# A change to a kernel

A Trainium2 kernel in raw Bass. Each change is traced through the code before it is run; then its result is given, and at the end why.

## The inputs

From the reference program:

~~~python
kernel_name = 'mk_flamingo_gated_d1_seqx_r8_d8fb70'
~~~

The reference program's inputs, by name, type and shape:

~~~text
x: float32 [8, 256, 128]
ctx_1024: float32 [8, 1601, 128]
g_xattn: float32 [1]
g_ffn: float32 [1]
L0_xattn_Wq: float32 [128, 128]
L0_xattn_Wkv: float32 [16, 128]
L0_xattn_Wc: float32 [128, 128]
L0_ffn_router_w: float32 [32, 128]
L0_ffn_router_bias: float32 [32]
L0_ffn_gate_w: float32 [32, 128, 128]
L0_ffn_up_w: float32 [32, 128, 128]
L0_ffn_down_w: float32 [32, 128, 128]
L0_ffn_sgate_w: float32 [512, 128]
L0_ffn_sup_w: float32 [512, 128]
L0_ffn_sdown_w: float32 [128, 512]
~~~

## The kernel

This version passes the check below. Parts that the changes do not touch are left out, as marked.

~~~python
import concourse.bass as bass
from concourse import mybir
from contextlib import ExitStack
F32, BF16, F16, U32 = mybir.dt.float32, mybir.dt.bfloat16, mybir.dt.float16, mybir.dt.uint32
ALU, ACT, AX = mybir.AluOpType, mybir.ActivationFunctionType, mybir.AxisListType
B, L, D, M = 8, 256, 128, 1601
H, DH = 16, 8
LT = L // 128
CHUNK = [401, 400, 400, 400]
CSTART = [0, 401, 801, 1201]
NSTACK = 48
EPS = 1e-5
NT = B * L // 128
E, K, HID = 32, 4, 128
SHC = 4
NDENSE = NT * K
ITEMS = NDENSE + E
PAIRS = ITEMS // 2
TABLE = E + NT + NT + 1 + NDENSE + 128 + 128
STAGES = 5
class Count:
    def __init__(self, per, const):
        self.per, self.const = per, const
    def __mul__(self, k):
        return Count(self.per * k, self.const * k)
    def __add__(self, k):
        return Count(self.per, self.const + k)
    def __sub__(self, k):
        return self + -k
class Step:
    def __init__(self, it, c):
        self.it, self.c = it, c
    def on(self, stage):
        return 0 <= self.c - stage < B if self.it is None else True
    def b(self, stage):
        return Count(2, self.c - stage)
    def half(self, stage):
        return Count(1, (self.c - stage) // 2)
    def par(self, stage):
        return (self.c - stage) % 2
    def value(self, count):
        if self.it is None:
            return count.const
        return self.it * count.per + count.const
    def wait(self, eng, sem, count):
        if self.it is None and count.const <= 0:
            return
        assert count.const > 0, (sem, count.const)
        eng.wait_ge(sem, self.value(count))
def build(nc, x, ctx_rows, ctx_t, wq_t, wk_rep, wv_t, wc_t, kmask, g_xattn, g_ffn, table, router_t, router_bias,
          gate_up_t, down_t, sgate_t, sup_t, sdown_t, out):
    ctx = ExitStack()
    with ctx:
        def sb(name, shape, dt=F32):
            return ctx.enter_context(nc.sbuf_tensor(name, shape, dt))
        def ps(name, shape, dt=F32):
            return ctx.enter_context(nc.psum_tensor(name, shape, dt))
        def sem(name):
            return ctx.enter_context(nc.semaphore(name))
        def sem2(name):
            return [sem(name + "0"), sem(name + "1")]
        q_scr = nc.dram_tensor("q_scr", (B, 3, DH, H, L), BF16).ap()
        att_scr = nc.dram_tensor("att_scr", (B, 4, 16, 1024), F32).ap()
        x2_scr = nc.dram_tensor("x2_scr", (B * L, D), F32).ap()
        y_scr = nc.dram_tensor("y_scr", (ITEMS, 128, D), F32).ap()
        ident = sb("ident", [128, 128])
# ... lines 67 to 124 left out
        at = 0
# ... lines 126 to 146 left out
        item_i = sb("item_i", [128, 2], U32)
        item_row = sb("item_row", [1, 2 * 128], U32)
# ... lines 149 to 152 left out
        xs_t = stacks[:, :].bitcast(F32)
        shared = wide[:, 0:2048].rearrange("p (t d) -> p t d", d=D)
        gathered = wide[:, 2048:4096].rearrange("p (b g d) -> p b g d", b=4, g=4)
        back = wide[:, 4096:6144].rearrange("p (b k d) -> p b k d", b=4, k=K)
        sel = back.rearrange("p b k d -> p (b k d)").rearrange("p (t k e) -> p t k e", t=NT, k=K)
        x_item = flat_probs[:, 0:512].rearrange("p (b w n) -> p b w n", b=2, w=2)
# ... lines 159 to 170 left out
        lg = ps("lg", [128, 2, 512])
        pv = ps("pv", [128, 512])
        misc = ps("misc", [128, 512])
# ... lines 174 to 192 left out
        NL, NA, NK_, NS_, NO = 6, 8, 4, 3, 4
        def passed(eng, st):
            if st.it is not None:
                eng.sem_inc(waits_passed, 1)
        class Chain:
            def __init__(self, eng, st, sm, stage, per):
                self.eng, self.st, self.sm, self.base, self.per, self.n = eng, st, sm, st.b(stage) * per, per, 0
            def link(self, ins, wait=True):
                self.n += 1
                ins.then_inc(self.sm, 1)
                if wait:
                    self.wait()
            def wait(self):
                self.st.wait(self.eng, self.sm, self.base + self.n)
                passed(self.eng, self.st)
            def end(self):
                assert self.n == self.per, self.n
        def dram_batch(ap, st, stage):
            return ap[bass.ds(st.value(st.b(stage)), 1)]
        def load_ctx(sp, st, stage):
            p = st.par(stage)
            st.wait(sp, score_done, st.b(stage) * 8 - 8)
            passed(sp, st)
            sp.dma_start(ctx_sb[:, p], dram_batch(ctx_t, st, stage).rearrange("o d m -> (o d) m")).then_inc(ctx_loaded[p], 16)
# ... lines 217 to 265 left out
        def pool_step(pool, st):
# ... lines 267 to 279 left out
            if st.on(1):
                for t in range(LT):
# ... lines 282 to 284 left out
                    nc.gpsimd.indirect_dma_start(
                        out=mem[:, t], out_offset=None, in_=ctx_rows,
                        in_offset=bass.IndirectOffsetOnAxis(ap=row_at[:, t], axis=0)).then_inc(mem_gathered[t], 16)
            if st.on(4):
                st.wait(pool, var2_ready, st.b(4) + 1)
                nc.gpsimd.tensor_tensor(rstd2[:, :], var_eps2[:, :], expo[:, :], ALU.pow).then_inc(rstd2_ready, 1)
            if st.on(0):
                p = st.par(0)
                st.wait(pool, q_ready, st.b(0) + 1)
                if st.it is None:
                    st.wait(pool, q_written[1 - p], Count(0, 48 * ((st.c + 1) // 2)) if p == 1 else Count(0, 48 * (st.c // 2)))
                else:
                    st.wait(pool, q_written[1 - p], (st.half(0) + p) * 48)
# ... lines 298 to 307 left out
        def score_tile(pe, st, t):
            p = st.par(1)
            for c, (at, n) in enumerate(zip(CSTART, CHUNK)):
                if t == 0:
                    st.wait(pe, max_reduced, st.b(3) * 16 + 12 + c + 1) if st.it is not None or st.c >= 3 else None
                    if st.it is None and st.c < 3:
                        st.wait(pe, score_copied, st.b(1) * 8 - 3 + c)
# ... lines 315 to 318 left out
                nc.tensor.matmul(ring[:, c, 0:n], q_t[:, p, 128 * t:128 * t + 128], ctx_sb[:, p, at:at + n],
                                 start=True, stop=True).then_inc(score_done, 1)
        def max_fill(pe, st, n):
            p = st.par(2)
# ... lines 323 to 342 left out
        def exp_fill(pe, st, n):
            p = st.par(3)
            c, j = n // 2, n % 2
            st.wait(pe, exp_done, st.b(3) * 16 + n - 1)
            nc.tensor.matmul(lg[:, n % 2], k_exp[:, p, 128 * j:128 * j + 128], q_exp[:, p, 512 * c:512 * c + 512],
                             start=True, stop=True).then_inc(exp_mm, 1)
        def pv_round(pe, st, r):
            p = st.par(3)
            st.wait(pe, kv_kept, st.b(3) * 2 + 2)
            st.wait(pe, exp_done, st.b(3) * 16 + 8 * r + 8)
            st.wait(pe, pv_copied, st.b(3) * 2 + r)
            for j in range(LT):
                for g in range(4):
                    c = 4 * r + g
                    last = nc.tensor.matmul(pv[32 * g:32 * g + 32], v_aug[:, p, j], probs[:, j, 512 * c:512 * c + 512],
                                            start=(j == 0), stop=(j == LT - 1))
            last.then_inc(pv_done, 1)
        def pe_step(pe, st):
# ... lines 361 to 370 left out
            if st.on(0):
                st.wait(pe, xn_ready, st.b(0) * LT + LT)
                st.wait(pe, shift_ready, st.b(3) * 2 + 2) if st.on(3) else None
                for t in range(LT):
                    last = nc.tensor.transpose(misc[:, 128 * t:128 * t + 128], xn[:, t], ident[:, :])
# ... lines 376 to 384 left out
            if st.on(0):
                st.wait(pe, xn_t_ready, st.b(0) + 1)
                nc.tensor.matmul(misc[:, 0:L], wq_sb[:, :], xn_t[:, :], start=True, stop=True).then_inc(q_done, 1)
            if st.on(3):
                p = st.par(3)
# ... lines 390 to 449 left out
        def copy_scores(act, st, t):
            if t == 0:
                st.wait(act, argmax_read, st.b(1) * LT - 1)
            else:
                st.wait(act, argmax_read, st.b(1) * LT)
            for c, (at, n) in enumerate(zip(CSTART, CHUNK)):
                st.wait(act, score_done, st.b(1) * 8 + 4 * t + c + 1)
                nc.scalar.copy(score_sb[:, t, at:at + n], ring[:, c, 0:n]).then_inc(score_copied, 1)
        def exp_tile(act, st, n):
            c, j = n // 2, n % 2
            st.wait(act, exp_mm, st.b(3) * 16 + n + 1)
            if n % 8 == 0:
                st.wait(act, pv_done, st.b(3) * 2 + n // 8 - 1)
            nc.scalar.activation(probs[:, j, 512 * c:512 * c + 512], lg[:, n % 2], ACT.Exp,
                                 scale=DH ** -0.5).then_inc(exp_done, 1)
        def act_step(act, st):
            if st.on(1):
                copy_scores(act, st, 0)
            if st.on(0):
                st.wait(act, xn_t_done, st.b(0) + 1)
                st.wait(act, q_done, st.b(0))
                nc.scalar.copy(xn_t[:, :], misc[:, 0:L]).then_inc(xn_t_ready, 1)
            if st.on(1):
                copy_scores(act, st, 1)
            if st.on(0):
# ... lines 475 to 477 left out
                st.wait(act, q_split, st.b(0) * 4 - 4)
                nc.scalar.copy(q_t[:, p], misc[:, 0:L]).then_inc(q_ready, 1)
            if st.on(3):
                for n in range(12):
                    exp_tile(act, st, n)
                st.wait(act, pv_done, st.b(3) * 2 + 1)
                st.wait(act, att_written, st.b(3) * 64)
                nc.scalar.copy(att_raw[:, 0], pv[:, :]).then_inc(pv_copied, 1)
            if st.on(4):
                st.wait(act, x2_t_done, st.b(4) + 1)
                nc.scalar.copy(x2_t[:, :], misc[:, 0:L]).then_inc(x2_t_ready, 1)
                nc.scalar.copy(x2_all[:, bass.ds(st.value(st.b(4) * L), L)], misc[:, 0:L]).then_inc(x2_t_ready, 1)
            if st.on(1):
                st.wait(act, mem_t_done, st.b(1) + 1)
                st.wait(act, kv_done, st.b(1))
                nc.scalar.copy(mem_t[:, :], misc[:, 0:L]).then_inc(mem_t_ready, 1)
            if st.on(3):
                for n in range(12, 16):
                    exp_tile(act, st, n)
            if st.on(3):
                st.wait(act, pv_done, st.b(3) * 2 + 2)
                nc.scalar.copy(att_raw[:, 1], pv[:, :]).then_inc(pv_copied, 1)
        def argmax_tile(dve, st, t, ch):
            st.wait(dve, score_copied, st.b(1) * 8 + 4 * t + 4)
            passed(dve, st)
            ch.link(nc.vector.max(top8[:, t], score_sb[:, t]))
            nc.vector.max_index(top_at[:, t], top8[:, t], score_sb[:, t]).then_inc(argmax_read, 1)
            st.wait(dve, argmax_read, st.b(1) * LT + t + 1)
            st.wait(dve, mem_gathered[t], st.b(1) * 16)
            passed(dve, st)
            nc.vector.tensor_tensor(row_at[:, t], top_at[:, t, 0:1], row_base[:, :], ALU.add).then_inc(row_ready, 1)
        def reduce_max(dve, st, n):
            p = st.par(2)
            t, hp = n // 8, n % 8
            st.wait(dve, max_done, st.b(2) * 16 + n + 1)
            nc.vector.tensor_reduce(row_max[:, p, t, 2 * hp:2 * hp + 2], ring[:, n % 4].rearrange("p (w m) -> p w m", w=2),
                                    AX.X, ALU.max).then_inc(max_reduced, 1)
        def dve_step(dve, st):
            if st.on(3):
                p = st.par(3)
                st.wait(dve, max_reduced, st.b(3) * 16 + 16)
                st.wait(dve, shift_t_done, st.b(3))
                nc.vector.tensor_scalar(neg_max[:, :], row_max[:, p], -1.0, None, ALU.mult).then_inc(neg_ready, 1)
            if st.on(0):
                p = st.par(0)
                ch = Chain(dve, st, dve_ln, 0, 2 * LT)
                xb = x_in[:, bass.ds(st.value(st.b(0) * LT), LT)]
                for t in range(LT):
                    ch.link(nc.vector.bn_stats(stats[:, t], xb[:, t]), wait=False)
                ch.wait()
                for t in range(LT):
                    ch.link(nc.vector.bn_aggr(mean_var[:, t], stats[:, t]), wait=False)
                ch.wait()
                ch.end()
                nc.vector.tensor_scalar(var_eps[:, :], mean_var[:, :, 1], EPS, None, ALU.add).then_inc(var_ready, 1)
                st.wait(dve, rstd_ready, st.b(0) + 1)
                st.wait(dve, xn_t_done, st.b(0))
# ... lines 535 to 537 left out
            if st.on(3):
                st.wait(dve, shift_t_done, st.b(3) + 1)
                st.wait(dve, shift_loaded, st.b(3) * 32)
                nc.vector.tensor_copy(shift_hi[:, :], misc[0:H, 0:L]).then_inc(shift_ready, 1)
                st.wait(dve, shift_ready, st.b(3) * 2 + 1)
                nc.vector.tensor_tensor(shift_lo[:, :], misc[0:H, 0:L], shift_hi[:, :], ALU.subtract).then_inc(shift_ready, 1)
            if st.on(1):
                argmax_ch = Chain(dve, st, dve_argmax, 1, LT)
# ... lines 546 to 555 left out
            if st.on(1):
                argmax_tile(dve, st, 1, argmax_ch)
                argmax_ch.end()
                st.wait(dve, row_ready, st.b(1) * LT + LT)
                nc.vector.tensor_scalar(row_base[:, :], row_base[:, :], float(M), None, ALU.add).then_inc(row_base_set, 1)
                st.wait(dve, row_base_set, st.b(1) + 2)
            for n in range(4, 16):
                if st.on(2):
                    reduce_max(dve, st, n)
                if n == 8 and st.on(4):
# ... lines 566 to 573 left out
                    for t in range(LT):
                        ch.link(nc.vector.bn_stats(stats2[:, t], xb[:, t]), wait=False)
                    ch.wait()
                    for t in range(LT):
                        ch.link(nc.vector.bn_aggr(mean_var2[:, t], stats2[:, t]), wait=False)
                    ch.wait()
                    ch.end()
                    nc.vector.tensor_scalar(var_eps2[:, :], mean_var2[:, :, 1], EPS, None, ALU.add).then_inc(var2_ready, 1)
                if n == 11 and st.on(4):
                    st.wait(dve, rstd2_ready, st.b(4) + 1)
# ... lines 584 to 592 left out
            if st.on(1):
# ... lines 594 to 597 left out
                st.wait(dve, kv_kept, st.b(1) * 2 - 2)
                nc.vector.tensor_copy(v_raw[:, p], misc[:, L:L + LT * DH].rearrange("p (j v) -> p j v", v=DH)).then_inc(v_ready, 1)
                ch.link(nc.vector.tensor_copy(k_work[:, 0], keys))
                ch.link(nc.vector.scalar_tensor_tensor(k_rest[:, :], k_work[:, 0], kmask_sb[:, 0:1], keys, ALU.mult, ALU.add))
# ... lines 602 to 604 left out
                nc.vector.scalar_tensor_tensor(k_max[:, p], k_work[:, 1], kmask_sb[:, 1:2], k_rest[:, :],
                                               ALU.mult, ALU.add).then_inc(k_ready, 1)
        def run(nc_engine, eng, step):
            for c in range(STAGES - 1):
                step(eng, Step(None, c))
            with eng.Fori(0, (B - STAGES + 1) // 2) as it:
                for u in range(2):
                    step(eng, Step(it, STAGES - 1 + u))
            for c in range(B, B + STAGES - 1):
                step(eng, Step(None, c))
        routed = sem("routed")
        exp_ready, mask_ready, rank_done, onehots_ready, slot_done = (
            sem("exp_ready"), sem("mask_ready"), sem("rank_done"), sem("onehots_ready"), sem("slot_done"))
        slot_ready, items_ready, items_loaded, pos_ready = sem("slot_ready"), sem("items_ready"), sem("items_loaded"), sem("pos_ready")
        sh_done, sh_silu, sh_hid, sh_out, sh_copied = sem("sh_done"), sem("sh_silu"), sem("sh_hid"), sem("sh_out"), sem("sh_copied")
        rows_gathered = [sem(f"rows_gathered{i}") for i in range(4)]
        xs_done, xs_copied = sem("xs_done"), sem("xs_copied")
        item_x, gu_done, silu_done, hid_ready = sem("item_x"), sem("gu_done"), sem("silu_done"), sem("hid_ready")
        hid_t_done, hid_t_ready, y_done, y_copied = sem("hid_t_done"), sem("hid_t_ready"), sem("y_done"), sem("y_copied")
        y_stored = [sem("y_stored0"), sem("y_stored1")]
        back_gathered = [sem(f"back_gathered{i}") for i in range(4)]
        mixed, result_ready, out_stored = sem("mixed"), sem("result_ready"), [sem(f"out_stored{i}") for i in range(4)]
        pad_zeroed = sem("pad_zeroed")
        token_named, pos_named = sem("token_named"), sem("pos_named")
        def bc(ap, axis, shape):
            return ap.unsqueeze(axis).broadcast_to(shape)
        def softmax_and_top(dve):
            n = [0]
            def step(ins):
                n[0] += 1
                ins.then_inc(routed, 1)
                dve.wait_ge(routed, n[0])
            top1, total, inv, four, inv4 = (small[:, i] for i in range(5))
            ex = onehot.rearrange("p t k e -> p (t k e)")[:, 0:NT * E].rearrange("p (t e) -> p t e", e=E)
            dve.wait_ge(logit_ready, B)
            step(nc.vector.tensor_reduce(top1, logits[:, :], AX.X, ALU.max))
            step(nc.vector.tensor_tensor(logits[:, :], logits[:, :], bc(top1, 2, [128, NT, E]), ALU.subtract))
            dve.wait_ge(exp_ready, 1)
# ... lines 643 to 645 left out
            for t in range(NT):
                ins = nc.vector.max(top_p[:, t], logits[:, t])
            step(ins)
            for t in range(NT):
# ... lines 650 to 671 left out
            def positions(base):
                step(nc.vector.tensor_tensor(ranks[:, :], lg[:, 0].rearrange("p (t e) -> p t e", e=E), bc(base, 1, [128, NT, E]), ALU.add))
                step(nc.vector.tensor_tensor(sel, onehot, bc(ranks[:, :], 2, [128, NT, K, E]), ALU.mult))
                step(nc.vector.tensor_reduce(pos[:, :], sel, AX.X, ALU.add))
# ... lines 676 to 680 left out
            for t in range(NT):
                for k in range(K):
                    nc.vector.tensor_scalar(onehot_g[:, t * K + k], rows_f16[:, 128:128 + NDENSE], pos_g[:, t, k:k + 1],
                                            token_no[:, t:t + 1], ALU.is_equal, ALU.mult)
                    nc.vector.tensor_scalar(onehot_r[:, t * K + k], rows_f16[:, 0:128], pos_r[:, t, k:k + 1],
                                            None, ALU.is_equal).then_inc(onehots_ready, 1)
            ended, no_e, g, at_tile, at_start, off = (item[:, c:c + 1] for c in range(6))
            cmp, hot = counts[:, 8], counts[:, 9]
# ... lines 689 to 699 left out
            step(nc.vector.tensor_copy(item_i[:, 0:1], no_e))
            nc.vector.tensor_copy(item_i[:, 1:2], off).then_inc(items_ready, 1)
            dve.wait_ge(slot_done, 1)
            nc.vector.tensor_copy(slot_token[:, :], misc[:, 0:NDENSE]).then_inc(slot_ready, 1)
            step(nc.vector.tensor_scalar(row_base_e, tile_at, 128.0, None, ALU.mult))
            positions(row_base_e)
# ... lines 706 to 719 left out
        def pe_shared(pe, n):
            for c in range(SHC):
                b = 2 * (c % 2)
                if isinstance(n, int):
                    if 4 * n + c >= 2:
                        pe.wait_ge(sh_hid, 4 * n + c - 1)
                else:
                    pe.wait_ge(sh_hid, n * 4 + (c - 1))
                xs = x2_all[:, bass.ds(n * 512, 512)]
                nc.tensor.matmul(ring[:, b], sgate_sb[:, c], xs, start=True, stop=True)
                nc.tensor.matmul(ring[:, b + 1], sup_sb[:, c], xs, start=True, stop=True).then_inc(sh_done, 1)
            pe.wait_ge(sh_hid, n * 4 + 4)
            if not isinstance(n, int) or n:
                pe.wait_ge(sh_copied, n)
            for t in range(4):
                for c in range(SHC):
                    last = nc.tensor.matmul(pv[:, 128 * t:128 * t + 128], hid_s[:, c, 128 * t:128 * t + 128], sdown_sb[:, c],
                                            start=(c == 0), stop=(c == SHC - 1))
            last.then_inc(sh_out, 1)
        def act_shared(act, n):
            for c in range(SHC):
                act.wait_ge(sh_done, n * 4 + (c + 1))
                if isinstance(n, int):
                    if 4 * n + c >= 2:
                        act.wait_ge(sh_hid, 4 * n + c - 1)
                else:
                    act.wait_ge(sh_hid, n * 4 + (c - 1))
                nc.scalar.activation(silu_s[:, c % 2], ring[:, 2 * (c % 2)], ACT.Silu).then_inc(sh_silu, 1)
            act.wait_ge(sh_out, n + 1)
            nc.scalar.copy(shared.rearrange("p t d -> p (t d)")[:, bass.ds(n * 512, 512)], pv[:, :]).then_inc(sh_copied, 1)
        def dve_shared(dve, n):
            for c in range(SHC):
                dve.wait_ge(sh_silu, n * 4 + (c + 1))
                if (not isinstance(n, int) or n) and c == 0:
                    dve.wait_ge(sh_out, n)
                nc.vector.tensor_tensor(hid_s[:, c], silu_s[:, c % 2], ring[:, 2 * (c % 2) + 1], ALU.mult).then_inc(sh_hid, 1)
        def pe_xs(pe, n, u, first):
            pe.wait_ge(rows_gathered[u], (n - u) * 16 + 64)
            if not first or u >= 2:
                pe.wait_ge(xs_copied, n - 1)
            for g in range(4):
                last = nc.tensor.transpose(lg[:, u % 2, 128 * g:128 * g + 128], gathered[:, u, g], ident[:, :])
            last.then_inc(xs_done, 1)
        def act_xs(act, n, u):
            act.wait_ge(xs_done, n + 1)
            nc.scalar.copy(xs_t[:, bass.ds(n * 512, 512)], lg[:, u % 2]).then_inc(xs_copied, 1)
        def pool_rows(pool, n, u, first):
            if not first:
                pool.wait_ge(xs_done, n - 3)
                pool.sem_inc(waits_passed, 1)
            nc.gpsimd.tensor_copy(token_now[:, u], slot_token[:, bass.ds(n * 4, 4)]).then_inc(token_named, 1)
            pool.wait_ge(token_named, n + 1)
            if not first:
                pool.sem_inc(waits_passed, 1)
            for g in range(4):
                nc.gpsimd.indirect_dma_start(
                    out=gathered[:, u, g], out_offset=None, in_=x2_scr,
                    in_offset=bass.IndirectOffsetOnAxis(ap=token_now[:, u, g:g + 1], axis=0)).then_inc(rows_gathered[u], 16)
        def item_value(eng, q, w, c, top):
            return eng.value_load(item_row[0:1, bass.ds(q * 4 + (2 * w + c), 1)], min_val=0, max_val=top)
        def pe_gate_up(pe, q, b, first):
            pe.wait_ge(item_x, q + 1)
            if not first:
                pe.wait_ge(hid_ready, q - 1)
            for w in range(2):
                e = item_value(pe, q, w, 0, E - 1)
                last = nc.tensor.matmul(ring[:, b, 256 * w:256 * w + 256], x_item[:, b, w], gu_sb[:, bass.ds(e, 1)].rearrange("p o n -> p (o n)"),
                                        start=True, stop=True)
            last.then_inc(gu_done, 1)
        def pe_transpose_hid(pe, q, b, first):
            pe.wait_ge(hid_ready, q + 1)
            if not first:
                pe.wait_ge(hid_t_ready, q - 1)
            for w in range(2):
                last = nc.tensor.transpose(ring[:, 2 + b, 128 * w:128 * w + 128], hid[:, b, w], ident[:, :])
            last.then_inc(hid_t_done, 1)
        def pe_down(pe, q, b, first):
            pe.wait_ge(hid_t_ready, q + 1)
            if not first:
                pe.wait_ge(y_copied, q - 1)
            for w in range(2):
                e = item_value(pe, q, w, 0, E - 1)
                last = nc.tensor.matmul(lg[:, b, 128 * w:128 * w + 128], hid_t[:, b, w], down_sb[:, bass.ds(e, 1)].rearrange("p o n -> p (o n)"),
                                        start=True, stop=True)
            last.then_inc(y_done, 1)
        def dve_item_x(dve, q, b, first):
            if not first:
                dve.wait_ge(gu_done, q - 1)
            for w in range(2):
                off = item_value(dve, q, w, 1, NDENSE * 128)
                last = nc.vector.tensor_copy(x_item[:, b, w], xs_t[:, bass.ds(off, 128)])
            last.then_inc(item_x, 1)
        def dve_hid(dve, q, b, first):
            dve.wait_ge(silu_done, q + 1)
            if not first:
                dve.wait_ge(hid_t_done, q - 1)
            nc.vector.tensor_tensor(hid[:, b], silu_e[:, b], ring[:, b].rearrange("p (w c n) -> p w c n", w=2, c=2)[:, :, 1],
                                    ALU.mult).then_inc(hid_ready, 1)
        def act_silu(act, q, b, first):
            act.wait_ge(gu_done, q + 1)
            if not first:
                act.wait_ge(hid_ready, q - 1)
            nc.scalar.activation(silu_e[:, b], ring[:, b].rearrange("p (w c n) -> p w c n", w=2, c=2)[:, :, 0],
                                 ACT.Silu).then_inc(silu_done, 1)
        def act_hid_t(act, q, b, first):
            act.wait_ge(hid_t_done, q + 1)
            if not first:
                act.wait_ge(y_done, q - 1)
            nc.scalar.copy(hid_t[:, b].rearrange("p w n -> p (w n)"), ring[:, 2 + b, 0:256]).then_inc(hid_t_ready, 1)
        def act_y(act, q, b, first):
            act.wait_ge(y_done, q + 1)
            if not first:
                act.wait_ge(y_stored[b], q * 8 - 8 * b)
            nc.scalar.copy(y_sb[:, b].rearrange("p w n -> p (w n)"), lg[:, b, 0:256]).then_inc(y_copied, 1)
        def sp_y(sp, q, b):
            sp.wait_ge(y_copied, q + 1)
            if not isinstance(q, int):
                sp.sem_inc(waits_passed, 1)
            sp.dma_start(y_scr[bass.ds(q * 2, 2)].rearrange("w p d -> p w d"), y_sb[:, b]).then_inc(y_stored[b], 16)
        def pairs(eng, parts):
            deepest = max(lag for _, lag in parts)
            head = 2 + deepest + deepest % 2
            for s in range(head):
                for f, lag in parts:
                    if s - lag >= 0:
                        f(eng, s - lag, (s - lag) % 2, s - lag < 2)
            with eng.Fori(0, (PAIRS - head) // 2) as it:
                for u in range(2):
                    for f, lag in parts:
                        f(eng, it * 2 + (head + u - lag), (head + u - lag) % 2, False)
            for s in range(PAIRS, PAIRS + deepest):
                for f, lag in parts:
                    if s - lag < PAIRS:
                        f(eng, s - lag, (s - lag) % 2, False)
        def pool_back(pool, n, u, first):
            if not first:
                pool.wait_ge(mixed, n * 4 - 12)
                pool.sem_inc(waits_passed, 1)
            nc.gpsimd.tensor_copy(pos_now[:, u], pos_i[:, 0].rearrange("p t k -> p (t k)")[:, bass.ds(n * K, K)]).then_inc(pos_named, 1)
            pool.wait_ge(pos_named, n + 1)
            if not first:
                pool.sem_inc(waits_passed, 1)
            for k in range(K):
                nc.gpsimd.indirect_dma_start(
                    out=back[:, u, k], out_offset=None, in_=y_scr.rearrange("g p d -> (g p) d"),
                    in_offset=bass.IndirectOffsetOnAxis(ap=pos_now[:, u, k:k + 1], axis=0)).then_inc(back_gathered[u], 16)
        def dve_mix(dve, n, u, first):
            dve.wait_ge(back_gathered[u], (n - u) * 16 + 64)
            if not first:
                dve.wait_ge(out_stored[u], (n - u) * 4)
            for k in range(K):
                acc = shared[:, bass.ds(n, 1)] if k == 0 else mix[:, u].unsqueeze(1)
                nc.vector.scalar_tensor_tensor(mix[:, u].unsqueeze(1), back[:, u, k].unsqueeze(1),
                                               weight[:, bass.ds(n, 1), k:k + 1].rearrange("p a b -> p (a b)"),
                                               acc, ALU.mult, ALU.add).then_inc(mixed, 1)
                dve.wait_ge(mixed, n * 4 + (k + 1))
            nc.vector.scalar_tensor_tensor(result[:, u].unsqueeze(1), mix[:, u].unsqueeze(1), tgf[:, :],
                                           x_in[:, bass.ds(n, 1)], ALU.mult, ALU.add).then_inc(result_ready, 1)
        def sp_out(sp, n, u):
            sp.wait_ge(result_ready, n + 1)
            if not isinstance(n, int):
                sp.sem_inc(waits_passed, 1)
            sp.dma_start(out.rearrange("b (t p) d -> p (b t) d", p=128)[:, bass.ds(n, 1)].rearrange("p o d -> p (o d)"),
                         result[:, u]).then_inc(out_stored[u], 16)
        def quads(eng, f, first_arg=True):
            for u in range(4):
                f(eng, u, u, True) if first_arg else f(eng, u, u)
            with eng.Fori(1, NT // 4) as it:
                for u in range(4):
                    f(eng, it * 4 + u, u, False) if first_arg else f(eng, it * 4 + u, u)
        block = ctx.enter_context(nc.Block())
        @block.sync
        def _(sp):
            for dst, src in ((wq_sb, wq_t), (wkr_sb, wk_rep), (wv_sb, wv_t), (wc_sb, wc_t), (kmask_sb, kmask),
                             (router_sb, router_t)):
                sp.dma_start(dst[:, :], src).then_inc(consts_loaded, 16)
            for dst, src in ((gx, g_xattn), (gf, g_ffn), (bias_sb, router_bias)):
                sp.dma_start(dst[:, :], src.rearrange("(o a) -> o a", o=1).broadcast_to([128, dst.shape[1]])).then_inc(consts_loaded, 16)
            for b in range(B):
                sp.dma_start(x_in[:, b * LT:(b + 1) * LT], x[b].rearrange("(t p) d -> p t d", p=128)).then_inc(x_loaded, 16)
            run(nc.sync, sp, sp_step)
            sp.wait_ge(items_ready, 1)
            sp.dma_start(item_row[:, :], item_i[:, :]).then_inc(items_loaded, 16)
            pairs(sp, [(lambda e, q, b, first: sp_y(e, q, b), 0)])
            quads(sp, sp_out, False)
            for b in range(2):
                sp.wait_ge(y_stored[b], 16 * PAIRS // 2)
            sp.wait_ge(x2_stored, 16 * B + 1)
            for u in range(4):
                sp.wait_ge(out_stored[u], 16 * NT // 4)
        @block.gpsimd
        def _(pool):
            nc.gpsimd.memset(ident[:, :], 0.0).then_inc(ident_ready, 1)
            pool.wait_ge(ident_ready, 1)
            nc.gpsimd.affine_select(out=ident[:, :], in_=ident[:, :], compare_op=ALU.not_equal, fill=1.0, base=0,
                                    pattern=[[-1, 128]], channel_multiplier=1).then_inc(ident_ready, 1)
            nc.gpsimd.memset(expo[:, :], -0.5).then_inc(presets, 1)
            nc.gpsimd.memset(k_exp[:, :], 1.0).then_inc(presets, 1)
            nc.gpsimd.memset(v_aug[:, :], 0.0).then_inc(presets, 1)
            pool.wait_ge(presets, 3)
            nc.gpsimd.memset(v_aug[:, :, :, DH:16], 1.0).then_inc(presets, 1)
            nc.gpsimd.memset(xs_t[:, NDENSE * 128:NDENSE * 128 + 128], 0.0).then_inc(pad_zeroed, 1)
            pool.wait_ge(presets, 4)
            run(nc.gpsimd, pool, pool_step)
            pool.wait_ge(x2_stored, 16 * B + 1)
            pool.wait_ge(slot_ready, 1)
            quads(pool, pool_rows)
            pool.wait_ge(pos_ready, 1)
            for b in range(2):
                pool.wait_ge(y_stored[b], 16 * PAIRS // 2)
            quads(pool, pool_back)
        @block.scalar
        def _(act):
            act.dma_start(tab[:, :], table).then_inc(ffn_loaded, 16)
            act.dma_start(sgate_sb[:, :], sgate_t.rearrange("d (c h) -> d c h", c=SHC)).then_inc(ffn_loaded, 16)
            act.dma_start(sup_sb[:, :], sup_t.rearrange("d (c h) -> d c h", c=SHC)).then_inc(ffn_loaded, 16)
            act.dma_start(sdown_sb[:, :], sdown_t.rearrange("(c h) d -> h c d", c=SHC)).then_inc(ffn_loaded, 16)
            act.dma_start(gu_sb[:, :], gate_up_t).then_inc(ffn_loaded, 16)
            act.dma_start(down_sb[:, :], down_t).then_inc(ffn_loaded, 16)
            act.wait_ge(consts_loaded, 144)
            nc.scalar.activation(tgx[:, :], gx[:, :], ACT.Tanh).then_inc(tanh_ready, 1)
            nc.scalar.activation(tgf[:, :], gf[:, :], ACT.Tanh).then_inc(tanh_ready, 1)
            run(nc.scalar, act, act_step)
            act.wait_ge(routed, 2)
            nc.scalar.activation(logits[:, :], logits[:, :], ACT.Exp).then_inc(exp_ready, 1)
            act_shared(act, 0)
            with act.Fori(1, NT // 4) as it:
                act_shared(act, it)
            for u in range(4):
                act_xs(act, u, u)
            with act.Fori(1, NDENSE // 16) as it:
                for u in range(4):
                    act_xs(act, it * 4 + u, u)
            pairs(act, [(act_y, 2), (act_hid_t, 1), (act_silu, 0)])
        @block.tensor
        def _(pe):
            pe.wait_ge(ident_ready, 2)
            pe.wait_ge(presets, 4)
            pe.wait_ge(consts_loaded, 144)
            run(nc.tensor, pe, pe_step)
            pe_route(pe)
            pe.wait_ge(ffn_loaded, 96)
            pe_shared(pe, 0)
            with pe.Fori(1, NT // 4) as it:
                pe_shared(pe, it)
            for u in range(4):
                pe_xs(pe, u, u, True)
            with pe.Fori(1, NDENSE // 16) as it:
                for u in range(4):
                    pe_xs(pe, it * 4 + u, u, False)
            pe.wait_ge(items_loaded, 16)
            pe.wait_ge(xs_copied, NDENSE // 4)
            pairs(pe, [(pe_down, 2), (pe_transpose_hid, 1), (pe_gate_up, 0)])
        @block.vector
        def _(dve):
            nc.vector.memset(row_base[:, :], 0).then_inc(row_base_set, 1)
            nc.vector.memset(x2[:, :], 0.0).then_inc(x2_stored, 1)
            nc.vector.memset(ones_bf[:, :], 1.0)
            dve.wait_ge(ffn_loaded, 96)
            nc.vector.tensor_copy(tri_bf[:, :], triangle)
            nc.vector.tensor_copy(rows_f16[:, 0:128], row_no)
            nc.vector.tensor_copy(rows_f16[:, 128:128 + NDENSE], dense_no)
            dve.wait_ge(row_base_set, 1)
            dve.wait_ge(consts_loaded, 144)
            dve.wait_ge(tanh_ready, 2)
            dve.wait_ge(x_loaded, B * 16)
            run(nc.vector, dve, dve_step)
            softmax_and_top(dve)
            dve_shared(dve, 0)
            with dve.Fori(1, NT // 4) as it:
                dve_shared(dve, it)
            dve.wait_ge(xs_copied, NDENSE // 4)
            dve.wait_ge(pad_zeroed, 1)
            dve.wait_ge(items_loaded, 16)
            pairs(dve, [(dve_item_x, 0), (dve_hid, 0)])
            dve.wait_ge(sh_copied, NT // 4)
            quads(dve, dve_mix)
def kernel(**inp):
    import numpy as np
    import concourse.bacc as bacc
    from concourse.bass_utils import run_bass_kernel_spmd
    f = {k: np.ascontiguousarray(v) for k, v in inp.items()}
    ctx_in = f["ctx_1024"]
    wkv = f["L0_xattn_Wkv"]
    order = [8 * (8 * r + 2 * j + w) + dd for j in range(4) for dd in range(DH) for r in range(2) for w in range(2)]
    mask = np.zeros((NSTACK, 2), np.float32)
    mask[24:, 0] = -1.0
    mask[40:, 1] = -1.0
    part = np.arange(128, dtype=np.float32)[:, None]
    def row(n, scale=1):
        return np.tile(np.arange(n, dtype=np.float32) * scale, (128, 1))
    table = np.concatenate([row(E), row(NT, 128), row(NT, 128) + part, part, row(NDENSE), row(128),
                            np.triu(np.ones((128, 128), np.float32), 1)], 1)
    gate, up, down = (f["L0_ffn_" + n] for n in ("gate_w", "up_w", "down_w"))
    arrays = {
        "x": f["x"], "ctx_rows": ctx_in.reshape(B * M, D), "ctx_t": ctx_in.transpose(0, 2, 1), "wq_t": f["L0_xattn_Wq"].T,
        "wk_rep": np.tile(wkv[0:DH].T, (1, 6)), "wv_t": wkv[DH:].T, "wc_t": f["L0_xattn_Wc"].T[order],
        "kmask": mask, "g_xattn": f["g_xattn"], "g_ffn": f["g_ffn"], "table": table,
        "router_t": f["L0_ffn_router_w"].T, "router_bias": f["L0_ffn_router_bias"],
        "gate_up_t": np.concatenate([gate, up], 1).transpose(2, 0, 1), "down_t": down.transpose(2, 0, 1),
        "sgate_t": f["L0_ffn_sgate_w"].T, "sup_t": f["L0_ffn_sup_w"].T, "sdown_t": f["L0_ffn_sdown_w"].T,
    }
    arrays = {k: np.ascontiguousarray(v) for k, v in arrays.items()}
    nc = bacc.Bacc("TRN2", target_bir_lowering=False, num_devices=1)
    args = [nc.dram_tensor("in_" + k, v.shape, mybir.dt.from_np(v.dtype), kind="ExternalInput").ap() for k, v in arrays.items()]
    out = nc.dram_tensor("out", (B, L, D), F32, kind="ExternalOutput").ap()
    build(nc, *args, out)
    r = run_bass_kernel_spmd(nc, [{"in_" + k: v for k, v in arrays.items()}], core_ids=[0])
    return r.results[0]["out"]
~~~

## The check

Each version is built for the chip and then run in the instruction-level simulator with its race detector on. The run must end, and the outputs must be finite and agree with the reference within bounds. A version can fail by a data race, a semaphore race, a deadlock, NaN or inf, wrong values, a read of memory that it has not written, or a refusal by the build. The simulator fills memory that was never written with NaN and refuses most reads of bytes that still belong to an earlier tile.

## Change 1, to the kernel above

~~~diff
--- before.py
+++ after.py
@@ -625,6 +625,7 @@
         back_gathered = [sem(f"back_gathered{i}") for i in range(4)]
         mixed, result_ready, out_stored = sem("mixed"), sem("result_ready"), [sem(f"out_stored{i}") for i in range(4)]
         pad_zeroed = sem("pad_zeroed")
+        xs_bank = [pv, misc]
         token_named, pos_named = sem("token_named"), sem("pos_named")
         def bc(ap, axis, shape):
             return ap.unsqueeze(axis).broadcast_to(shape)
@@ -754,18 +755,18 @@
                     dve.wait_ge(sh_out, n)
                 nc.vector.tensor_tensor(hid_s[:, c], silu_s[:, c % 2], ring[:, 2 * (c % 2) + 1], ALU.mult).then_inc(sh_hid, 1)
         def pe_xs(pe, n, u, first):
-            pe.wait_ge(rows_gathered[u], (n - u) * 16 + 64)
-            if not first or u >= 2:
+            pe.wait_ge(rows_gathered[u], (n - u) * 32 + 64)
+            if not first:
                 pe.wait_ge(xs_copied, n - 1)
             for g in range(4):
-                last = nc.tensor.transpose(lg[:, u % 2, 128 * g:128 * g + 128], gathered[:, u, g], ident[:, :])
+                last = nc.tensor.transpose(xs_bank[u][:, 128 * g:128 * g + 128], gathered[:, u, g], ident[:, :])
             last.then_inc(xs_done, 1)
-        def act_xs(act, n, u):
+        def act_xs(act, n, u, first):
             act.wait_ge(xs_done, n + 1)
-            nc.scalar.copy(xs_t[:, bass.ds(n * 512, 512)], lg[:, u % 2]).then_inc(xs_copied, 1)
+            nc.scalar.copy(xs_t[:, bass.ds(n * 512, 512)], xs_bank[u][:, :]).then_inc(xs_copied, 1)
         def pool_rows(pool, n, u, first):
             if not first:
-                pool.wait_ge(xs_done, n - 3)
+                pool.wait_ge(xs_done, n - 1)
                 pool.sem_inc(waits_passed, 1)
             nc.gpsimd.tensor_copy(token_now[:, u], slot_token[:, bass.ds(n * 4, 4)]).then_inc(token_named, 1)
             pool.wait_ge(token_named, n + 1)
@@ -775,82 +776,103 @@
                 nc.gpsimd.indirect_dma_start(
                     out=gathered[:, u, g], out_offset=None, in_=x2_scr,
                     in_offset=bass.IndirectOffsetOnAxis(ap=token_now[:, u, g:g + 1], axis=0)).then_inc(rows_gathered[u], 16)
-        def item_value(eng, q, w, c, top):
-            return eng.value_load(item_row[0:1, bass.ds(q * 4 + (2 * w + c), 1)], min_val=0, max_val=top)
-        def pe_gate_up(pe, q, b, first):
+        def item_values(engine, at, n, c, top):
+            _, values = nc.values_load_multi_w_load_instructions(
+                item_row[0:1, bass.ds(at + 128 * c, n)], engines=[engine], min_val=0, max_val=top,
+                skip_runtime_bounds_check_because="VectorE has clamped them to the table's range")
+            return values
+        def pe_gate_up(pe, q, b, first, experts):
             pe.wait_ge(item_x, q + 1)
             if not first:
                 pe.wait_ge(hid_ready, q - 1)
             for w in range(2):
-                e = item_value(pe, q, w, 0, E - 1)
+                e = experts[w]
                 last = nc.tensor.matmul(ring[:, b, 256 * w:256 * w + 256], x_item[:, b, w], gu_sb[:, bass.ds(e, 1)].rearrange("p o n -> p (o n)"),
                                         start=True, stop=True)
             last.then_inc(gu_done, 1)
-        def pe_transpose_hid(pe, q, b, first):
+        def pe_transpose_hid(pe, q, b, first, experts):
             pe.wait_ge(hid_ready, q + 1)
             if not first:
                 pe.wait_ge(hid_t_ready, q - 1)
             for w in range(2):
                 last = nc.tensor.transpose(ring[:, 2 + b, 128 * w:128 * w + 128], hid[:, b, w], ident[:, :])
             last.then_inc(hid_t_done, 1)
-        def pe_down(pe, q, b, first):
+        def pe_down(pe, q, b, first, experts):
             pe.wait_ge(hid_t_ready, q + 1)
             if not first:
                 pe.wait_ge(y_copied, q - 1)
             for w in range(2):
-                e = item_value(pe, q, w, 0, E - 1)
+                e = experts[w]
                 last = nc.tensor.matmul(lg[:, b, 128 * w:128 * w + 128], hid_t[:, b, w], down_sb[:, bass.ds(e, 1)].rearrange("p o n -> p (o n)"),
                                         start=True, stop=True)
             last.then_inc(y_done, 1)
-        def dve_item_x(dve, q, b, first):
+        def dve_item_x(dve, q, b, first, rows):
             if not first:
                 dve.wait_ge(gu_done, q - 1)
             for w in range(2):
-                off = item_value(dve, q, w, 1, NDENSE * 128)
-                last = nc.vector.tensor_copy(x_item[:, b, w], xs_t[:, bass.ds(off, 128)])
+                last = nc.vector.tensor_copy(x_item[:, b, w], xs_t[:, bass.ds(rows[w], 128)])
             last.then_inc(item_x, 1)
-        def dve_hid(dve, q, b, first):
+        def dve_hid(dve, q, b, first, _):
             dve.wait_ge(silu_done, q + 1)
             if not first:
                 dve.wait_ge(hid_t_done, q - 1)
             nc.vector.tensor_tensor(hid[:, b], silu_e[:, b], ring[:, b].rearrange("p (w c n) -> p w c n", w=2, c=2)[:, :, 1],
                                     ALU.mult).then_inc(hid_ready, 1)
-        def act_silu(act, q, b, first):
+        def act_silu(act, q, b, first, _):
             act.wait_ge(gu_done, q + 1)
             if not first:
                 act.wait_ge(hid_ready, q - 1)
             nc.scalar.activation(silu_e[:, b], ring[:, b].rearrange("p (w c n) -> p w c n", w=2, c=2)[:, :, 0],
                                  ACT.Silu).then_inc(silu_done, 1)
-        def act_hid_t(act, q, b, first):
+        def act_hid_t(act, q, b, first, _):
             act.wait_ge(hid_t_done, q + 1)
             if not first:
                 act.wait_ge(y_done, q - 1)
             nc.scalar.copy(hid_t[:, b].rearrange("p w n -> p (w n)"), ring[:, 2 + b, 0:256]).then_inc(hid_t_ready, 1)
-        def act_y(act, q, b, first):
+        def act_y(act, q, b, first, _):
             act.wait_ge(y_done, q + 1)
             if not first:
                 act.wait_ge(y_stored[b], q * 8 - 8 * b)
             nc.scalar.copy(y_sb[:, b].rearrange("p w n -> p (w n)"), lg[:, b, 0:256]).then_inc(y_copied, 1)
-        def sp_y(sp, q, b):
+        def sp_y(sp, q, b, first, _):
             sp.wait_ge(y_copied, q + 1)
             if not isinstance(q, int):
                 sp.sem_inc(waits_passed, 1)
             sp.dma_start(y_scr[bass.ds(q * 2, 2)].rearrange("w p d -> p w d"), y_sb[:, b]).then_inc(y_stored[b], 16)
-        def pairs(eng, parts):
-            deepest = max(lag for _, lag in parts)
-            head = 2 + deepest + deepest % 2
-            for s in range(head):
-                for f, lag in parts:
-                    if s - lag >= 0:
-                        f(eng, s - lag, (s - lag) % 2, s - lag < 2)
-            with eng.Fori(0, (PAIRS - head) // 2) as it:
-                for u in range(2):
+        def run_items(eng, parts, engine=None, column=0, top=0, group=None, chase=False):
+            back = max(lag for _, lag in parts)
+            def turn(j, groups, wait):
+                start, peeled = (0, True) if isinstance(j, int) and j == 0 else (2 * back, False)
+                values = item_values(engine, j * 8 - start, 8 + start, column, top) if engine else None
+                for s in range(4):
+                    if wait:
+                        eng.wait_ge(xs_copied, j * 2 + (s // 2 + 1))
                     for f, lag in parts:
-                        f(eng, it * 2 + (head + u - lag), (head + u - lag) % 2, False)
-            for s in range(PAIRS, PAIRS + deepest):
-                for f, lag in parts:
-                    if s - lag < PAIRS:
-                        f(eng, s - lag, (s - lag) % 2, False)
+                        if peeled and s < lag:
+                            continue
+                        at = start + 2 * (s - lag)
+                        f(eng, j * 4 + (s - lag), (s - lag) % 2, peeled and s - lag < 2, values[at:at + 2] if engine else None)
+                    if groups and s % 2:
+                        group(eng, j * 2 + (2 + s // 2), s // 2, False)
+            if group:
+                group(eng, 0, 0, True)
+                group(eng, 1, 1, True)
+            turn(0, group, chase)
+            last_group_turn = (NDENSE // 4 - 2) // 2
+            last_chase_turn = NDENSE // 8
+            split = last_group_turn if group else last_chase_turn if chase else PAIRS // 4
+            with eng.Fori(1, split) as j:
+                turn(j, group, chase)
+            if split < PAIRS // 4:
+                with eng.Fori(split, PAIRS // 4) as j:
+                    turn(j, None, False)
+            if back:
+                values = item_values(engine, ITEMS - 2 * back, 2 * back, column, top) if engine else None
+                for s in range(back):
+                    for f, lag in parts:
+                        if s < lag:
+                            at = 2 * back + 2 * (s - lag)
+                            f(eng, PAIRS + s - lag, (s - lag) % 2, False, values[at:at + 2] if engine else None)
         def pool_back(pool, n, u, first):
             if not first:
                 pool.wait_ge(mixed, n * 4 - 12)
@@ -899,8 +921,9 @@
                 sp.dma_start(x_in[:, b * LT:(b + 1) * LT], x[b].rearrange("(t p) d -> p t d", p=128)).then_inc(x_loaded, 16)
             run(nc.sync, sp, sp_step)
             sp.wait_ge(items_ready, 1)
-            sp.dma_start(item_row[:, :], item_i[:, :]).then_inc(items_loaded, 16)
-            pairs(sp, [(lambda e, q, b, first: sp_y(e, q, b), 0)])
+            sp.dma_start(item_row[0:1, 0:128], item_i[:, 0:1]).then_inc(items_loaded, 16)
+            sp.dma_start(item_row[0:1, 128:256], item_i[:, 1:2]).then_inc(items_loaded, 16)
+            run_items(sp, [(sp_y, 0)])
             quads(sp, sp_out, False)
             for b in range(2):
                 sp.wait_ge(y_stored[b], 16 * PAIRS // 2)
@@ -923,7 +946,11 @@
             run(nc.gpsimd, pool, pool_step)
             pool.wait_ge(x2_stored, 16 * B + 1)
             pool.wait_ge(slot_ready, 1)
-            quads(pool, pool_rows)
+            for u in range(2):
+                pool_rows(pool, u, u, True)
+            with pool.Fori(1, NDENSE // 8) as it:
+                for u in range(2):
+                    pool_rows(pool, it * 2 + u, u, False)
             pool.wait_ge(pos_ready, 1)
             for b in range(2):
                 pool.wait_ge(y_stored[b], 16 * PAIRS // 2)
@@ -945,12 +972,7 @@
             act_shared(act, 0)
             with act.Fori(1, NT // 4) as it:
                 act_shared(act, it)
-            for u in range(4):
-                act_xs(act, u, u)
-            with act.Fori(1, NDENSE // 16) as it:
-                for u in range(4):
-                    act_xs(act, it * 4 + u, u)
-            pairs(act, [(act_y, 2), (act_hid_t, 1), (act_silu, 0)])
+            run_items(act, [(act_silu, 0), (act_hid_t, 1), (act_y, 2)], group=act_xs)
         @block.tensor
         def _(pe):
             pe.wait_ge(ident_ready, 2)
@@ -962,14 +984,8 @@
             pe_shared(pe, 0)
             with pe.Fori(1, NT // 4) as it:
                 pe_shared(pe, it)
-            for u in range(4):
-                pe_xs(pe, u, u, True)
-            with pe.Fori(1, NDENSE // 16) as it:
-                for u in range(4):
-                    pe_xs(pe, it * 4 + u, u, False)
-            pe.wait_ge(items_loaded, 16)
-            pe.wait_ge(xs_copied, NDENSE // 4)
-            pairs(pe, [(pe_down, 2), (pe_transpose_hid, 1), (pe_gate_up, 0)])
+            pe.wait_ge(items_loaded, 32)
+            run_items(pe, [(pe_gate_up, 0), (pe_transpose_hid, 1), (pe_down, 2)], mybir.EngineType.PE, 0, E - 1, group=pe_xs)
         @block.vector
         def _(dve):
             nc.vector.memset(row_base[:, :], 0).then_inc(row_base_set, 1)
@@ -988,10 +1004,9 @@
             dve_shared(dve, 0)
             with dve.Fori(1, NT // 4) as it:
                 dve_shared(dve, it)
-            dve.wait_ge(xs_copied, NDENSE // 4)
             dve.wait_ge(pad_zeroed, 1)
-            dve.wait_ge(items_loaded, 16)
-            pairs(dve, [(dve_item_x, 0), (dve_hid, 0)])
+            dve.wait_ge(items_loaded, 32)
+            run_items(dve, [(dve_hid, 2), (dve_item_x, 0)], mybir.EngineType.DVE, 1, NDENSE * 128, chase=True)
             dve.wait_ge(sh_copied, NT // 4)
             quads(dve, dve_mix)
 def kernel(**inp):
~~~

### Trace

1. Diff, in order.
- `xs_bank = [pv, misc]`: new names for two PSUM banks.
- `pe_xs`: transposes go to `xs_bank[u]` instead of `lg[:, u % 2]`. The gather wait becomes `(n - u) * 32 + 64`, and the `xs_copied` wait only applies when not first.
- `act_xs`: reads `xs_bank[u]`.
- `pool_rows`: `xs_done` wait is `n - 1`, two slots.
- `item_value` becomes `item_values`: loads many registers at once; column at `128 * c`.
- Item parts take a values argument; `dve_item_x` uses `rows[w]`.
- `pairs` becomes `run_items`, with groups interleaved and an optional chase wait.
- SP: two DMAs fill `item_row`; `items_loaded` reaches 32.
- Pool, ACT, PE, DVE: drivers changed; DVE loses `xs_copied, NDENSE // 4` and `dve_hid` has lag 2.

2. Constants: NT=16, NDENSE=64, ITEMS=96, PAIRS=48, so 12 turns. There are 16 groups of four slots. `last_group_turn` = (16-2)//2 = 7. Groups 0 and 1 are issued ahead, turn 0 issues 2 and 3, and turns 1 to 6 issue 4 to 15. The total is 16, as the pool issues 2 plus 7*2.

3. Gather counts: each `pool_rows` adds 4*16=64 to `rows_gathered[u]`. n=0 waits 64; n=2 waits 2*32+64=128; n=14 waits 512, its eighth round. For u=1, n=15 waits 14*32+64=512. These match.

4. Can the pool overwrite `gathered[:, u]` too early? n=2 waits `xs_done` 1, so group 0 is transposed; n=15 waits 14, so group 13 is. `token_now[:, u]` was read by the same gather, which PE saw complete before that transpose. Closed by `pool.wait_ge(xs_done, n - 1)`.

5. Does reuse of a bank between groups hold? PE group 2 into `pv` waits `xs_copied` 1 (group 0 copied); group 3 into `misc` waits 2; group 15 waits 14. ACT waits `xs_done` n+1. Steady state is ordered.

6. Who used `pv` before group 0? `pe_shared` writes it: `nc.tensor.matmul(pv[:, 128 * t:128 * t + 128], hid_s...)`, ending in `last.then_inc(sh_out, 1)`. ACT reads it in `nc.scalar.copy(shared..., pv[:, :]).then_inc(sh_copied, 1)`. For n=0 there is no earlier shared copy. For n=1, 2, 3 PE waits `sh_copied` 1, 2, 3. The copy of n=3 raises `sh_copied` to 4.

7. Which wait stands between PE's n=3 matmuls and the first transpose into `pv`? PE runs `pe.wait_ge(items_loaded, 32)`, then `group(eng, 0, 0, True)`, hence `pe.wait_ge(rows_gathered[0], 64)`. `first` is True, so the `xs_copied` wait is skipped. Then `transpose(xs_bank[0][:, ...])` writes `pv`. No `sh_copied` 4 appears.

8. Could either wait imply ACT's last copy? `items_loaded` comes from SP after `items_ready`, which DVE raises inside `softmax_and_top`, before `dve_shared`. `rows_gathered[0]` comes from the pool after `x2_stored` and `slot_ready`; `slot_ready` is raised in the same DVE phase. The pool's first two groups wait for nothing of ACT's shared work. So neither leads back to the fourth `sh_copied`. DVE's `sh_copied, NT // 4` comes only before `quads(dve, dve_mix)`.

9. Timing: ACT may begin copying `pv` only when `sh_out` reaches 4, the completion of PE's last shared matmul. PE's next engine work is the transposes into that same bank, whose waits were probably met during the shared phase. The Trainium skill's PSUM page makes a TensorE write with a ScalarE read in one bank × quadrant a collision, and here the bytes are the same too. Before the change the transposes went to `lg`, so this copy was not exposed. This is an unordered write after read.

10. `misc` for group 1: DVE's `slot_token` copy of `misc` raises `slot_ready`, which leads through the gather to PE. Any later use in lines 706 to 719 or in `pe_route` is left out; no claim.

11. `item_row`: old layout interleaved column pairs at `q * 4 + 2w + c`. Now 0:128 holds experts, 128:256 offsets, read at `at + 128 * c`. Turn 1 loads from 4, 12 values; pair q=2 (s=0, lag 2) takes index 0, item 4, which is right. Tail: from 92, s=0 lag 2 gives index 0, item 92 = pair 46. Largest index is 95. How many registers the builder allows is not known.

12. Does DVE chase far enough? Turn j, s waits `xs_copied` 2j + s//2 + 1. Item i = 8j+2s+w belongs to group i//4 = 2j + s//2. If packed offsets never exceed 128*i, reads stay in copied groups; the code that makes `off` is left out. Turn 7 reaches 16, and later turns read after all copies.

13. Deadlock? DVE step 4j waits for group 2j, which PE issues after its step 4j-3. That step's `pe_transpose_hid(4j-4)` needs `dve_hid(4j-4)`, done in DVE step 4j-2. DVE step 4j+2 needs group 2j+1, after PE step 4j-1, whose transpose needs hid 4j-2, done in DVE step 4j. PE `gate_up(q)` waits `hid_ready` q-1, hid(q-2), which DVE places before `item_x(q)`. ACT's `hid_t(s-1)` precedes PE's `pe_down(s-1)` one step on. No cycle.

14. `lg` for `pe_down`: the first use waits `hid_t_ready`, which follows `item_x` from DVE after `softmax_and_top`, so DVE's reads of `lg` in `positions` are finished. `ring[:, 0]` for `gate_up(0)` is ordered by `item_x` after `dve_shared`.

15. Weighing: counts, slots and lags close; register loading and offsets stay partly unseen. The fault on printed lines is at group 0: PE's transpose into `pv` against ACT's fourth shared copy, with no edge on any schedule. The forecast is a data race, reported at the end of the shared phase, before any wrong output could be compared.

Verdict before the run: it fails with a data race (chance of passing: 6 in 100).

### Result

The version failed with a data race.

~~~text
PsumBankConflict: PSUM bank conflict (core 0): Activation READ(pv) and the earlier PE WRITE(pv) both use PSUM bank 6, partitions 0-31, and nothing orders them: the earlier instruction is PE instruction #900 and engine Activation is only synchronized with PE instructions through #896.
Prior Instruction I-3240 :  PE Matmult out=[dt.float32@pv_set+384:[[512, 128], [1, 128]]] in=[dt.float32@ident_set:[[128, 128], [1, 128]], dt.float32@wide_set+2432:[[6404, 128], [1, 128]]] start_tensor_calc=True stop_tensor_calc=True is_transpose=True tile_size=(128, 128) tile_position=(0, 0)  update:S[xs_done]++1
Current Instruction I-1668 : ACT TensorCopy out=[dt.float32@wide_set:R[Activation_tmp_1673][[6404, 128], [1, 512]]] in=[dt.float32@pv_set:[[512, 128], [1, 512]]]  update:S[sh_copied]++1
~~~

## Trying a fix

Steps 6 to 9 found this fault. PE #900, a transpose at `pv_set+384`, fits group 0's fourth; Activation's `pv` read raises `sh_copied`, and Activation knows PE only through #896. The repair is PE's missing wait for the fourth `sh_copied` before the groups start.

~~~diff
--- before.py
+++ after.py
@@ -986,4 +986,5 @@
                 pe_shared(pe, it)
             pe.wait_ge(items_loaded, 32)
+            pe.wait_ge(sh_copied, NT // 4)
             run_items(pe, [(pe_gate_up, 0), (pe_transpose_hid, 1), (pe_down, 2)], mybir.EngineType.PE, 0, E - 1, group=pe_xs)
         @block.vector
~~~

`NT // 4` is 4, the total that `act_shared` raises, so the last read of `pv` ends before group 0 writes it. ACT's fourth copy needs only `sh_out` 4, which PE has already issued, so no deadlock arises. Later groups keep their `xs_copied` waits. What remains is a fault that the first one hid: the item offsets behind the chase waits, or buffers named on left-out lines, now that groups and items overlap. A pass is likely. Chance of passing: 84 in 100.

The patched version passed the check.

The passing run confirms the added wait, which stands before PE's first write of `pv` after the shared loop; the patched version was not run on a chip. It cures the fault, giving up the overlap of groups 0 and 1 with ACT's last shared copy. The forecast's "Later groups keep their `xs_copied` waits" is wrong for group 1: `if not first` skips that wait there too. Group 1 writes `misc`, not `pv`.

## Why change 1 failed

The rule is in the message and in the Trainium skill's PSUM page: a TensorE write and a ScalarE read must not meet in one bank and quadrant. Before change 1 the transposes went to `lg`, so ACT's last shared copy had no such neighbour.

On a chip, overlap raises `PSUM_COLLISION` with wrong reads, and an early overwrite gives wrong shared values (not run).

The trace in hindsight. The forecast of the trace was right: a data race on `pv`. Steps 6 to 9 decided it. Step 15's "with no edge on any schedule" holds for the printed waits. Step 13's "DVE step 4j waits for group 2j, which PE issues after its step 4j-3" holds from group 2 on, while groups 0 and 1 are issued ahead of turn 0, as step 2 says. The pass of the patched version settles, for the simulator and these inputs, the doubts over register loading in step 11, the offsets in step 12 and `misc` in step 10, and bears out "No cycle" in step 13. Steps 8, 10, 12 and 14 leaned on left-out lines.

To carry over. When a change moves matmul or transpose output to another PSUM bank, find the last access of each other engine to that bank and its quadrants in the phase before, and check that the first new write is ordered after it, by its own wait or through a chain of waits; a wait for n inside the earlier loop does not cover the last trip's read.
